# Relative-position attention, routed experts, a gated recurrence and second routed experts

A Trainium2 kernel in raw Bass, and a series of changes to it. Each change is traced through the code, then its result is given.

The kernel runs attention over four batches as 64 score steps, in an order that `plan_attention` lays out and that the gpsimd, scalar, tensor and vector engines each walk in their own loop. A step handles two heads for one 128-row tile: the tensor engine writes scores into PSUM banks 0 and 1 or 2 and 3 and the diagonal blocks into `DA` (bank 4). The vector engine merges the diagonal, adds `delta` and takes the row maximum, and the scalar engine then applies `Exp` with that maximum, negated, as bias. After attention come routing with indirect DMA, expert tiles in a ring of three, a recurrence in the `middle` list, and a second set of experts. Counting semaphores carry every order between engines, and `own()` makes the vector engine wait for its own last counted instruction.

## The inputs

The reference program's inputs, by name, type and shape:

~~~text
L0_attn_inputs: float32 [4, 512, 128]
L0_attn_ln_gamma: float32 [128]
L0_attn_ln_beta: float32 [128]
L0_attn_Wq: float32 [16, 16]
L0_attn_bq: float32 [16]
L0_attn_Wk: float32 [16, 16]
L0_attn_bk: float32 [16]
L0_attn_Wv: float32 [16, 16]
L0_attn_bv: float32 [16]
L0_attn_Wp: float32 [16, 16]
L0_attn_u_bias: float32 [8, 16]
L0_attn_v_bias: float32 [8, 16]
L0_attn_Wo: float32 [128, 128]
L0_attn_bo: float32 [128]
L0_ffn_rms_w: float32 [128]
L0_ffn_gate_w: float32 [8, 128]
L0_ffn_W1: float32 [8, 128, 512]
L0_ffn_b1: float32 [8, 512]
L0_ffn_W2: float32 [8, 512, 128]
L0_ffn_b2: float32 [8, 128]
L1_attn_W_in: float32 [128, 512]
L1_attn_b_in: float32 [512]
L1_attn_conv_w: float32 [256, 1, 3]
L1_attn_conv_b: float32 [256]
L1_attn_Wa: float32 [256, 256]
L1_attn_ba: float32 [256]
L1_attn_Wb: float32 [256, 256]
L1_attn_bb: float32 [256]
L1_attn_Wc: float32 [256, 256]
L1_attn_bc: float32 [256]
L1_attn_Wo: float32 [256, 128]
L1_attn_bo: float32 [128]
L1_attn_gamma: float32 [128]
L1_attn_beta: float32 [128]
L1_ffn_router_w: float32 [128, 14]
L1_ffn_w1: float32 [14, 128, 256]
L1_ffn_b1: float32 [14, 256]
L1_ffn_w2: float32 [14, 256, 128]
L1_ffn_b2: float32 [14, 128]
~~~

## The kernel

This version passes the check below. Parts that the changes do not touch are left out, as marked.

~~~python
from contextlib import ExitStack
import numpy as np
import concourse.bass as bass
from concourse import mybir
from concourse.alu_op_type import AluOpType as ALU
F32 = mybir.dt.float32
I32 = mybir.dt.int32
U32 = mybir.dt.uint32
ACT = mybir.ActivationFunctionType
AX = mybir.AxisListType
P = 128
B, S, D = 4, 512, 128
TB = S // P
NTOK = B * TB
H, DH = 8, 16
HG = 4
NG = H // HG
SCALE = float(D) ** -0.5
E0, F0 = 8, 512
E1, F1 = 14, 256
INNER = 256
NC = INNER // P
RING = 3
HP = 32
STEPS = B * NG * 2 * TB
def slot_tiles(experts):
    most = (B * S + experts * (P - 1)) // P
    return -(-most // RING) * RING
# ... lines 29 to 31 left out
def columns(fields):
    at, out = 0, {}
    for name, width in fields:
        out[name] = (at, width)
        at += width
    return out, at
FIELDS_A = [("ident", P), ("tri", P), ("wqT", P), ("wk0", P), ("wk1", P), ("wv", D), ("m1_0", P), ("m2_0", P),
            ("m1_1", P), ("m2_1", P), ("wp", P), ("pem", H), ("gamma", 1), ("beta", 1), ("bq", 1), ("v", 1),
            ("pmask", 2), ("bk0", 1), ("bk1", 1), ("u4", 4), ("v4", 4), ("bv", D), ("bo", D), ("wo", D)]
FIELDS_T = [("cos0", S), ("cos1", S), ("sin0", S), ("sin1", S), ("ka0", S), ("ka1", S), ("kd0", S), ("kd1", S)]
FIELDS_B = [("upper", P), ("ones", P), ("rms", D), ("gate", E0),
            ("rev0", NTOK * E0), ("run0", NTOK * E0), ("thr0", NTOK * E0), ("slot0", NT0 * E0)]
FIELDS_R = [("bo1", D), ("gamma1", 1), ("beta1", 1), ("win", 2 * INNER), ("bin", 2 * NC), ("cw", NC * 3), ("cb", NC),
# ... lines 45 to 47 left out
COL_A, WIDE_A = columns(FIELDS_A)
COL_T, WIDE_T = columns(FIELDS_T)
COL_B, WIDE_B = columns(FIELDS_B)
COL_R, WIDE_R = columns(FIELDS_R)
def plan_attention():
    jobs, plan = [], []
    def put(event):
        if event[0] == "job":
            jobs.append(event[1:])
            plan.append(("job", len(jobs) - 1))
        else:
            plan.append(event)
    per = NG * 2 * TB
    later = {}
    def at(step, *events):
        later.setdefault(step, []).extend(events)
    for e in (("stats", 0), ("job", "pem", 0), ("job", "fold", 0), ("normz", 0), ("job", "bias", 0), ("job", "zT", 0),
              ("job", "k", 0, 0), ("kb", 0, 0), ("job", "t1", 0, 0), ("job", "t2", 0, 0), ("q", 0, 0), ("job", "corr", 0)):
        put(e)
    for i in range(TB):
        put(("delta", 0, i))
    at(0, ("job", "v", 0), ("job", "k", 0, 1), ("kb", 0, 1))
    at(1, ("job", "t1", 0, 1))
    at(2, ("job", "t2", 0, 1), ("q", 0, 1))
    for b in range(1, B):
        base = per * (b - 1)
        at(base, ("stats", b))
        at(base + 1, ("normz", b))
        at(base + 3, ("job", "zT", b))
        at(base + 4, ("job", "k", b, 0), ("kb", b, 0))
        at(base + 5, ("job", "k", b, 1), ("kb", b, 1))
        at(base + 6, ("job", "v", b))
        at(base + 7, ("job", "t1", b, 0))
        at(base + 8, ("job", "t2", b, 0), ("q", b, 0))
        at(base + 9, ("job", "corr", b))
        at(base + 10, ("job", "t1", b, 1))
        at(base + 11, ("job", "t2", b, 1), ("q", b, 1))
    for m in range(1, B * NG):
        for i in range(TB):
            at(8 * m + i - 5, ("delta", m, i))
    for b in range(B):
        base = per * b
        at(base + 11, ("ctx", 2 * b))
        at(base + 12, ("job", "ctxT", 2 * b))
        at(base + 19, ("ctx", 2 * b + 1))
        at(base + 20, ("job", "ctxT", 2 * b + 1))
        at(base + 21, ("job", "cxT", b))
        at(base + 22, ("job", "out", b))
        at(base + 23, ("post", b))
        at(base + 24, ("post2", b))
        at(base + 25, ("rms", b))
        at(base + 26, ("job", "xT", b))
        at(base + 28, ("job", "logits", b))
    plan += [("score", 0), ("exp", 0, 0), ("exp", 0, 1), ("score", 1)]
    for s in range(STEPS + 2 * per):
        if s < STEPS:
            plan.append(("turn", s, 0))
        if s + 1 < STEPS:
            plan.append(("exp", s + 1, 0))
        if TB <= s < STEPS + TB:
            plan.append(("values", s // TB - 1, s % TB))
        if s + 2 < STEPS:
            plan.append(("score", s + 2))
        if s < STEPS:
            plan.append(("turn", s, 1))
        if s + 1 < STEPS:
            plan.append(("exp", s + 1, 1))
        for e in later.pop(s, []):
            put(e)
    assert not later, later
    return jobs, plan
def plan_after_experts(l, steps_of=lambda b: [("normed", b)]):
    plan = [("gather", 0), ("gather", 1), ("sum", 0)]
    for b in range(1, B + 1):
        if b + 1 < B:
            plan.append(("gather", b + 1))
        if b < B:
            plan.append(("sum", b))
        plan += steps_of(b - 1)
    return plan
def plan_recurrence():
    head = {0: [("normed", 0)], 1: [("z", 0), ("in", 0), ("normed", 1)],
            2: [("conv", 0), ("normed", 2)], 3: [("normed", 3)]}
    plan = plan_after_experts(0, lambda b: head[b])
    for b in range(B + 1):
        if b + 1 < B:
            plan += [("z", b + 1), ("in", b + 1)]
        if b < B:
            plan += [("u", b)]
        if b >= 1:
            plan += [("out", b - 1)]
# ... lines 139 to 149 left out
def build(nc, x_in, ca_in, ct_in, cb_in, cr_in, wp0_in, wp1_in, out):
# ... lines 151 to 160 left out
    xs = [nc.dram_tensor(f"slots_in_{l}", (n * P, D), F32, kind="Internal").ap() for l, n in ((0, NT0), (1, NT1))]
    ys = [nc.dram_tensor(f"slots_out_{l}", (n * P, D), F32, kind="Internal").ap() for l, n in ((0, NT0), (1, NT1))]
    x_view = x_in.rearrange("b (t p) d -> p (b t) d", p=P)
    out_view = out.rearrange("b (t p) d -> p (b t) d", p=P)
    with ExitStack() as ctx:
        def sb(name, shape, dt=F32):
            return ctx.enter_context(nc.sbuf_tensor(name, shape, dt))
        def sem(name):
            return ctx.enter_context(nc.semaphore(name))
        banks = ctx.enter_context(nc.psum_tensor("banks", [P, 8, 512], F32))
# ... lines 171 to 173 left out
        def A(name, rows=slice(None)):
            at, w = COL_A[name]
            return ca[rows, at:at + w]
        def C(name, a=0, n=None, rows=slice(None)):
            at, w = COL_B[name]
            return cb[rows, at + a:at + a + (w - a if n is None else n)]
        QW = S + 1
        WW = max(WW0, WW1)
# ... lines 182 to 185 left out
        def by_batch(width):
            nonlocal at
            v = arena1[:, at:at + 2 * NG * width].rearrange("p (r g q) -> p r g q", r=2, g=NG)
            at += 2 * NG * width
            return v
# ... lines 191 to 193 left out
        def T(name):
            at, w = COL_T[name]
            return ct[:, at:at + w]
        PJ = S + 2
        REC = NC * (2 * PJ + 5 * S * 2 + 2 * S)
# ... lines 199 to 205 left out
        def R(name, a=0, n=None, rows=slice(None)):
            at, w = COL_R[name]
            return cr2[rows, at + a:at + a + (w - a if n is None else n)]
# ... lines 209 to 257 left out
        def rec(*dims):
            n = int(np.prod(dims))
            v = arena2[:, rec_at[0]:rec_at[0] + n]
            rec_at[0] += n
            names = "abc"[:len(dims)]
            return v.rearrange(f"p ({' '.join(names)}) -> p {' '.join(names)}", **{k: d for k, d in zip(names, dims)})
# ... lines 264 to 342 left out
        DA, PT, CTX, JOB = bank[4], bank[5], bank[6], bank[7]
        NPAIR = STEPS // TB
        def pair_of(p):
            b, g, hp = p // (2 * NG), p // 2 % NG, p % 2
            return b, g, 2 * hp
# ... lines 348 to 356 left out
        def after(name, *where):
            return done[number[(name, *where)]]
        block = ctx.enter_context(nc.Block())
        @block.sync
        def _(eng):
            eng.dma_start(xa[:, 0:TB, :], x_view[:, 0:TB, :]).then_inc(s_x[0], 16)
            eng.dma_start(ca[:, :], ca_in[:, :]).then_inc(s_ca, 16)
            eng.dma_start(ct, ct_in[:, :]).then_inc(s_ct, 16)
            eng.dma_start(xa[:, TB:, :], x_view[:, TB:, :]).then_inc(s_x[1], 16)
            eng.dma_start(cb[:, :], cb_in[:, :]).then_inc(s_cb, 16)
            eng.dma_start(wp0, wp0_in[:, :]).then_inc(s_w0, 16)
            eng.wait_ge(s_set, 3)
# ... lines 369 to 373 left out
                def load(m, r):
                    eng.wait_ge(s_xT[l], m - RING + 1)
                    eng.dma_start(xt[:, r, :], xs[l][bass.ds(m * P, P), :]).then_inc(s_xload[l][r], 16)
                def store(m, r):
                    eng.wait_ge(s_yb[l], m + 1)
                    eng.dma_start(ys[l][bass.ds(m * P, P), :], yb[:, r, :]).then_inc(s_ystore[l][r], 16)
# ... lines 380 to 403 left out
        def _(eng):
# ... lines 405 to 409 left out
            eng.wait_ge(s_vset, 1)
            eng.memset(vv.rearrange("p r t (h d) -> p (r t h) d", h=H)[:, :, DH:DH + 1], 1.0).then_inc(s_vset, 1)
            eng.wait_ge(s_set, 4)
            steps = [0]
            def rsqrt(var, dst, width, scale, eps, need):
                eng.wait_ge(*need)
                if steps[0]:
                    eng.wait_ge(s_gstep, steps[0])
                eng.tensor_scalar(dst, var, scale, eps, ALU.mult, ALU.add).then_inc(s_gstep, 1)
                steps[0] += 1
                eng.wait_ge(s_gstep, steps[0])
                eng.tensor_tensor(dst, dst, half[:, 0:width], ALU.pow).then_inc(s_pow, 1)
            for e in plan:
                kind, b = e[0], e[1]
                if kind == "stats":
                    rsqrt(mv[:, 0, :, 1], rstd[:, 0, :], TB, 1.0, 1e-5, (s_var, variance[e]))
                elif kind == "normz":
                    if b:
                        eng.wait_ge(s_job, number[("zT", b - 1)] + 1)
                    eng.wait_ge(s_pow, power[("stats", b)])
                    for t in range(TB):
                        eng.tensor_scalar(z[:, t, :], xa[:, b * TB + t, :], mv[:, 0, t, 0:1], rstd[:, 0, t:t + 1],
                                          ALU.subtract, ALU.mult).then_inc(s_z, 1)
                    eng.wait_ge(s_ca, 16)
                    if b == 1:
# ... lines 435 to 443 left out
                elif kind == "q" and b:
# ... lines 445 to 450 left out
                    eng.wait_ge(s_qs, 3 * n + 1)
                    eng.tensor_scalar(t3[:, :], qa[:, r, g, 1:QW], A("pmask")[:, 0:1], None, ALU.mult).then_inc(s_qs, 1)
                    eng.tensor_scalar(qb[:, r, g, :], qa[:, r, g, 0:S], A("pmask")[:, 1:2], None, ALU.mult)\
                       .then_inc(s_qs, 1)
                    eng.wait_ge(s_qs, 3 * n + 3)
                    eng.tensor_tensor(qb[:, r, g, :], qb[:, r, g, :], t3[:, :], ALU.add).then_inc(s_q, 1)
                elif kind == "delta":
# ... lines 458 to 460 left out
                    if m:
                        eng.wait_ge(s_fixed, 8 * (m - 1) + TB + i + 1)
                    eng.tensor_tensor(delta[:, i, :, :], A("ident").unsqueeze(1).broadcast_to([P, HG, P]),
                                      corr[:, b % 2, i, g * HG:(g + 1) * HG].unsqueeze(2).broadcast_to([P, HG, P]),
                                      ALU.mult).then_inc(s_delta, 1)
                elif kind == "post":
                    rsqrt(mv[:, 1, :, 1], rstd[:, 1, :], TB, 1.0, 1e-5, (s_var, variance[e]))
                elif kind == "post2":
                    eng.wait_ge(s_pow, power[("post", b)])
                    for t in range(TB):
                        eng.tensor_scalar(xb[:, b * TB + t, :], xb[:, b * TB + t, :], mv[:, 1, t, 0:1],
                                          rstd[:, 1, t:t + 1], ALU.subtract, ALU.mult).then_inc(s_x1, 1)
                elif kind == "rms":
                    rsqrt(ssq[:, b * TB:(b + 1) * TB], rstd[:, 2, :], TB, 1.0 / D, 1e-6, (s_sq, TB * (b + 1)))
            nvar = len(variance)
            def move(l, rows_from, ready):
                eng.wait_ge(s_zs, 16 * ((NT0 + NT1) // 3))
                eng.wait_ge(*ready)
                for t in range(NTOK):
                    eng.indirect_dma_start(xs[l][:, :], bass.IndirectOffsetOnAxis(ap=pos[:, t:t + 1], axis=0),
                                           rows_from[:, t, :], None).then_inc(s_disp[l], 16)
                for r in range(RING):
                    eng.wait_ge(s_ystore[l][r], 16 * ((NT0, NT1)[l] // RING))
            def gather(l, b):
                for t in range(b * TB, (b + 1) * TB):
                    eng.indirect_dma_start(xa[:, t, :], None, ys[l][:, :],
                                           bass.IndirectOffsetOnAxis(ap=pos[:, t:t + 1], axis=0))\
                       .then_inc(s_gath[l][b], 16)
            def deviations(l, kind, b, k):
                tiles = slice(b * TB, (b + 1) * TB)
                rsqrt(mva[:, k, tiles, 1], rstda[:, k, tiles], TB, 1.0, 1e-5, (s_var, nvar + place_of[(l, kind, b)]))
            move(0, xc, (s_rt, 4))
            for kind, b in middle:
# ... lines 494 to 500 left out
                elif kind == "u":
                    for c in range(NC):
                        eng.wait_ge(s_uf, NC * b + c + 1)
                        eng.wait_ge(s_rsg, NC * b + c + 1)
                        eng.tensor_tensor(uu[:, r, c, :], uu[:, r, c, :], sg[:, r, c, :], ALU.mult).then_inc(s_u, 1)
                elif kind == "gate":
                    for c in range(NC):
                        eng.wait_ge(s_ract, 3 * (NC * b + c) + 2)
                        eng.tensor_tensor(gb[:, r, c, :], gb[:, r, c, :], uu[:, r, c, :], ALU.mult).then_inc(s_bu, 1)
                elif kind == "scan":
                    for c in range(NC):
                        eng.wait_ge(s_scan, NC * b + c + 1)
                        eng.wait_ge(s_ract, 3 * (NC * b + c) + 3)
                        eng.tensor_tensor(ga[:, r, c, :], ga[:, r, c, :], gc[:, r, c, :], ALU.mult).then_inc(s_cy, 1)
                        eng.wait_ge(s_cy, 2 * (NC * b + c) + 1)
                        eng.tensor_tensor(ga[:, r, c, :], ga[:, r, c, :], uu[:, r, c, :], ALU.add).then_inc(s_cy, 1)
# ... lines 517 to 523 left out
        def _(eng):
            for kind, *w in plan:
                if kind == "exp":
                    s, jj = w
                    r = 2 * (s % 2) + jj
                    eng.wait_ge(s_fixed, s + 1)
                    if s >= 2:
                        eng.wait_ge(s_pT, 2 * (s - 2) + jj + 1)
                    eng.activation(prob[:, r, :], bank[r], ACT.Exp, bias=nmax[:, s % 2, jj:jj + 1]).then_inc(s_exp, 1)
                elif kind == "turn":
                    s, jj = w
# ... lines 535 to 569 left out
            def router_exp(l, E, need):
                eng.wait_ge(s_rt, need)
                eng.activation(rt[1][:, 0:NTOK * E], rt[0][:, 0:NTOK * E], ACT.Exp).then_inc(s_rte, 1)
            def experts(l, nt, F, func):
                CH = F // P
                def tile(m, r, first):
                    eng.wait_ge(s_h[l], m + 1)
                    if not first:
                        eng.wait_ge(s_y[l], m - (RING - 1))
                    for c in range(CH):
                        eng.activation(hT[:, r, c * P:(c + 1) * P], bank[r][:, c * P:(c + 1) * P], func,
                                       bias=wbuf[:, r, 2 * F + c:2 * F + c + 1]).then_inc(s_act[l], 1)
# ... lines 582 to 588 left out
            for kind, b in middle:
# ... lines 590 to 604 left out
                elif kind == "conv":
                    for c in range(NC):
                        eng.wait_ge(s_conv, NC * b + c + 1)
                        if b >= 1:
                            eng.wait_ge(s_uf, NC * (b - 1) + c + 1)
                        eng.activation(sc[:, c, :], cv[:, c, :], ACT.Sigmoid, bias=R("cb", c, 1)).then_inc(s_rs, 1)
                elif kind == "gate":
                    for c in range(NC):
# ... lines 613 to 627 left out
        def _(eng):
# ... lines 629 to 631 left out
            for kind, *w in plan:
                if kind == "score":
# ... lines 634 to 645 left out
                        eng.wait_ge(*(s_q, NG * (b - 1) + g + 1) if b else (s_q0, g + 1))
                        eng.wait_ge(s_kb, NG * b + g + 1)
                    mine, split = slice(i * P, (i + 1) * P), i * P
                    def diagonal(jj):
                        rows = slice(HP * (j0 + jj), HP * (j0 + jj + 1))
                        return eng.matmul(DA[:, jj * P:(jj + 1) * P], qa[rows, r, g, mine], ka[rows, r, g, mine],
                                          start=True, stop=True)
                    def before(jj):
                        rows = slice(HP * (j0 + jj), HP * (j0 + jj + 1))
                        if i:
                            eng.matmul(bank[2 * (s % 2) + jj][:, 0:split], qa[rows, r, g, mine], ka[rows, r, g, 0:split],
                                       start=True, stop=True)
                    def behind(jj):
                        rows = slice(HP * (j0 + jj), HP * (j0 + jj + 1))
                        eng.matmul(bank[2 * (s % 2) + jj][:, split:S], qb[rows, r, g, mine], kb[rows, r, g, split:S],
                                   start=True, stop=True)
                    diagonal(0).then_inc(s_d0, 1)
                    before(1)
                    before(0)
                    behind(1)
                    behind(0)
                    eng.wait_ge(s_d0, s + 1)
                    diagonal(1).then_inc(s_score, 1)
                elif kind == "turn":
                    s, jj = w
                    eng.wait_ge(s_exp, 2 * s + jj + 1)
                    if 2 * s + jj:
                        eng.wait_ge(s_pTs, 2 * s + jj)
                    for t in range(TB):
                        mm = eng.transpose(PT[:, t * P:(t + 1) * P], prob[:, 2 * (s % 2) + jj, t * P:(t + 1) * P], ident)
                    mm.then_inc(s_pT, 1)
                elif kind == "values":
                    p, t = w
                    b, g, j0 = pair_of(p)
                    if t == 0:
                        eng.wait_ge(s_pTs, 2 * TB * (p + 1))
                        eng.wait_ge(*after("v", b))
                        if p >= 2 and j0 == 0:
                            eng.wait_ge(s_cx, p // 2)
                    for jj in range(2):
                        j = j0 + jj
                        h = g * HG + j
                        mm = eng.matmul(CTX[HP * j:HP * (j + 1), :], vv[:, b % 2, t, h * HP:(h + 1) * HP],
                                        probT[:, p % 2, jj, t, :], start=(t == 0), stop=(t == TB - 1))
                    mm.then_inc(s_pv, 1)
                elif kind == "job":
# ... lines 692 to 711 left out
                    elif name == "zT":
                        eng.wait_ge(s_z, TB * (a[0] + 1))
                        for t in range(TB):
                            mm = eng.transpose(bk[:, t * P:(t + 1) * P], z[:, t, :], ident)
# ... lines 716 to 749 left out
                    elif name == "xT":
                        eng.wait_ge(s_xn2, TB * (a[0] + 1))
                        for t in range(TB):
                            mm = eng.transpose(bk[:, t * P:(t + 1) * P], xc[:, a[0] * TB + t, :], ident)
                    elif name == "logits":
                        eng.wait_ge(*after("xT", a[0]))
                        eng.wait_ge(s_cb, 16)
                        for t in range(TB):
                            mm = eng.matmul(bk[:, t * E0:(t + 1) * E0], xnT2[:, t * P:(t + 1) * P], C("gate"),
                                            start=True, stop=True)
                    mm.then_inc(s_job, 1)
            def counts(l, E):
                eng.wait_ge(s_rt, 4 * l + 2)
                eng.matmul(bank[0][:, 0:NTOK * E], C("upper"), rt[2][:, 0:NTOK * E], start=True, stop=True)\
                   .then_inc(s_rtp, 1)
                eng.matmul(bank[1][:, 0:NTOK * E], C("ones"), rt[2][:, 0:NTOK * E], start=True, stop=True)\
                   .then_inc(s_rtp, 1)
            def experts(l, nt, F):
                CH = F // P
                def transpose(m, r, it):
                    eng.wait_ge(s_xload[l][r], (it + 1) * 16)
                    if not (isinstance(m, int) and m == 0):
                        eng.wait_ge(s_xTs[l], m)
                    eng.transpose(bank[6][:, 0:P], xt[:, r, :], ident).then_inc(s_xT[l], 1)
                def hidden(m, r, first):
                    eng.wait_ge(s_xTs[l], m + 1)
                    eng.wait_ge(s_wb[l], m + 1)
                    if not first:
                        eng.wait_ge(s_act[l], (m - (RING - 1)) * CH)
                    for c in range(CH):
                        mm = eng.matmul(bank[r][:, c * P:(c + 1) * P], wbuf[:, r, c * P:(c + 1) * P], xTs[:, r, :],
                                        start=True, stop=True)
                    mm.then_inc(s_h[l], 1)
                def result(m, r, first):
                    eng.wait_ge(s_act[l], (m + 1) * CH)
                    if not first:
                        eng.wait_ge(s_yb[l], m - (RING - 1))
                    for c in range(CH):
                        mm = eng.matmul(bank[3 + r][:, 0:D], hT[:, r, c * P:(c + 1) * P],
                                        wbuf[:, r, F + c * D:F + (c + 1) * D], start=(c == 0), stop=(c == CH - 1))
                    mm.then_inc(s_y[l], 1)
# ... lines 791 to 859 left out
        def _(eng):
            last = [None]
            tally = {}
            def count(s):
                tally[s.name] = tally.get(s.name, 0) + 1
                last[0] = (s, tally[s.name])
                return s
            def own():
                eng.wait_ge(*last[0])
            eng.wait_ge(s_ca, 16)
            eng.tensor_tensor(col[:, 0:1], A("bq"), A("v"), ALU.add).then_inc(count(s_v), 1)
            eng.tensor_tensor(col[:, 4:8], A("u4"), A("v4"), ALU.subtract).then_inc(count(s_v), 1)
            own()
            eng.tensor_copy(colB, col[:, 0:1].broadcast_to([P, P])).then_inc(count(s_v), 1)
            def stats(rows, half_, sem_out):
                own()
                for t in range(TB):
                    eng.bn_stats(st[:, t, :], rows(t)).then_inc(count(s_v), 1)
                own()
                for t in range(TB):
                    eng.bn_aggr(mv[:, half_, t, :], st[:, t, :]).then_inc(count(sem_out if t == TB - 1 else s_v), 1)
            for kind, *w in plan:
                if kind == "stats":
                    b = w[0]
                    if b < 2:
                        eng.wait_ge(s_x[b], 16)
                    stats(lambda t: xa[:, b * TB + t, :], 0, s_var)
                elif kind == "score":
                    s = w[0]
                    p, i = divmod(s, TB)
                    b, g, j0 = pair_of(p)
                    pair = banks[:, 2 * (s % 2):2 * (s % 2) + 2, :]
                    eng.wait_ge(s_score, s + 1)
                    eng.copy_predicated(pair[:, :, i * P:(i + 1) * P],
                                        A("tri").bitcast(U32).unsqueeze(1).broadcast_to([P, 2, P]),
                                        DA[:, 0:2 * P].rearrange("p (j k) -> p j k", j=2)).then_inc(count(s_diag), 1)
                    wide = min(P, S - 1 - i * P)
                    beside_ = pair[:, :, i * P + 1:i * P + 1 + wide]
                    own()
                    if j0 == 0:
                        eng.wait_ge(s_delta, TB * (NG * b + g) + i + 1)
                    eng.tensor_tensor(beside_, beside_, delta[:, i, j0:j0 + 2, 0:wide], ALU.add).then_inc(count(s_v), 1)
                    own()
                    if s >= 2:
                        eng.wait_ge(s_exp, 2 * (s - 2) + 2)
                    eng.tensor_reduce(nmax[:, s % 2, :], pair, AX.X, ALU.max, negate=True).then_inc(count(s_fixed), 1)
                elif kind == "q" and w[0] == 0:
                    g = w[1]
                    own()
                    eng.tensor_tensor(qa[:, 0, g, 0:S], t1[:, :], t2[:, :], ALU.add).then_inc(count(s_v), 1)
                    own()
                    eng.wait_ge(s_set, 4)
                    eng.tensor_scalar(t3[:, :], qa[:, 0, g, 1:QW], A("pmask")[:, 0:1], None, ALU.mult)\
                       .then_inc(count(s_v), 1)
                    own()
                    eng.scalar_tensor_tensor(out=qb[:, 0, g, :], in0=qa[:, 0, g, 0:S], scalar=A("pmask")[:, 1:2],
                                             in1=t3[:, :], op0=ALU.mult, op1=ALU.add).then_inc(count(s_q0), 1)
                elif kind == "post":
                    b = w[0]
                    stats(lambda t: xb[:, b * TB + t, :], 1, s_var)
                elif kind == "job" and jobs[w[0]][0] not in by_act:
                    k = w[0]
                    name, *a = jobs[k]
                    bk = job_bank[k]
                    if name == "xT":
                        b = a[0]
                        eng.wait_ge(s_cb, 16)
                        eng.wait_ge(s_pow, power[("rms", b)])
                        for t in range(TB):
                            eng.scalar_tensor_tensor(out=xc[:, b * TB + t, :], in0=xb[:, b * TB + t, :],
                                                     scalar=rstd[:, 2, t:t + 1], in1=C("rms"),
                                                     op0=ALU.mult, op1=ALU.mult).then_inc(count(s_xn2), 1)
                    own()
                    eng.wait_ge(s_job, k + 1)
                    if name == "pem":
                        eng.tensor_copy(pm1[:, :], bk[:, 0:H]).then_inc(count(s_outd), 1)
                    elif name == "bias":
                        eng.tensor_tensor(few[:, 0:4], bk[:, 0:4], col[:, 4:8], ALU.add).then_inc(count(s_v), 1)
                        eng.tensor_copy(few[:, 4:4 + 2 * H], bk[:, 4:4 + 2 * H]).then_inc(count(s_outd), 1)
                    elif name == "k":
                        b, g = a
                        eng.wait_ge(s_ct, 16)
                        if b >= 2:
                            eng.wait_ge(s_score, (b - 1) * NG * 2 * TB)
                            eng.wait_ge(s_kb, NG * (b - 1))
                        eng.scalar_tensor_tensor(out=ka[:, b % 2, g, :], in0=bk, scalar=A(f"bk{g}"),
                                                 in1=T(f"ka{g}"), op0=ALU.add, op1=ALU.add).then_inc(count(s_outd), 1)
                    elif name == "v":
                        if a[0] >= 2:
                            eng.wait_ge(s_pv, (a[0] - 1) * 2 * NG * TB)
                        eng.wait_ge(s_vset, 2)
                        for t in range(TB):
                            eng.tensor_tensor(vv[:, a[0] % 2, t, :].rearrange("p (h d) -> p h d", h=H)[:, :, 0:DH],
                                              bk[:, t * D:(t + 1) * D].rearrange("p (h d) -> p h d", h=H),
                                              A("bv").rearrange("p (h d) -> p h d", h=H), ALU.add)\
                               .then_inc(count(s_outd if t == TB - 1 else s_v), 1)
                    elif name == "t1":
                        b, g = a
                        n = NG * b + g
                        if n > NG:
                            eng.wait_ge(s_q, n - NG)
                        eng.scalar_tensor_tensor(out=t1[:, :], in0=bk, scalar=few[:, 2 * g:2 * g + 1],
                                                 in1=T(f"cos{g}"), op0=ALU.add, op1=ALU.mult).then_inc(count(s_outd), 1)
                    elif name == "t2":
                        b, g = a
                        n = NG * b + g
                        if n > NG:
                            eng.wait_ge(s_q, n - NG)
                        eng.scalar_tensor_tensor(out=t2[:, :], in0=bk, scalar=few[:, 2 * g + 1:2 * g + 2],
                                                 in1=T(f"sin{g}"), op0=ALU.add, op1=ALU.mult).then_inc(count(s_outd), 1)
                    elif name == "corr":
                        b = a[0]
                        if b >= 2:
                            eng.wait_ge(s_delta, TB * NG * (b - 1))
                        eng.tensor_tensor(corr[:, b % 2, :, :], bk[:, 0:TB * H].rearrange("p (t h) -> p t h", t=TB),
                                          few[:, 4 + H:4 + 2 * H].unsqueeze(1).broadcast_to([P, TB, H]), ALU.add)\
                           .then_inc(count(s_outd), 1)
                    elif name == "ctxT":
                        b, g = divmod(a[0], NG)
                        rows = bk.rearrange("p (t j d) -> p t j d", t=TB, j=HG)
                        eng.reciprocal(rinv[:, :, :], rows[:, :, :, DH]).then_inc(count(s_v), 1)
                        own()
                        if b and g == 0:
                            eng.wait_ge(s_job, number[("cxT", b - 1)] + 1)
                        eng.tensor_tensor(cxq[:, :, g * HG * DH:(g + 1) * HG * DH].rearrange("p t (j d) -> p t j d", j=HG),
                                          rows[:, :, :, 0:DH], rinv[:, :, :].unsqueeze(3).broadcast_to([P, TB, HG, DH]),
                                          ALU.mult).then_inc(count(s_outd), 1)
                    elif name == "out":
                        b = a[0]
                        eng.wait_ge(s_xbo, b + 1)
                        eng.tensor_tensor(xb[:, b * TB:(b + 1) * TB, :], bk.rearrange("p (t d) -> p t d", t=TB),
                                          xb[:, b * TB:(b + 1) * TB, :], ALU.add).then_inc(count(s_outd), 1)
                    elif name == "xT":
                        if a[0]:
                            eng.wait_ge(s_job, number[("logits", a[0] - 1)] + 1)
                        eng.tensor_copy(xnT2[:, :], bk).then_inc(count(s_outd), 1)
                    elif name == "logits":
# ... lines 997 to 999 left out
            def route(l, E, nt, width, logits):
                N = NTOK * E
                K = (C, R)[l]
                def ie(v):
                    return v[:, 0:N].rearrange("p (i e) -> p i e", e=E)
                def ei(v):
                    return v[:, 0:N].rearrange("p (e i) -> p i e", e=E)
                def over_e(v):
                    return v.unsqueeze(2).broadcast_to([P, NTOK, E])
# ... lines 1009 to 1011 left out
                own()
                eng.tensor_reduce(top, ie(logits), AX.X, ALU.max).then_inc(count(s_v), 1)
                own()
                eng.tensor_tensor(ie(rt[0]), ie(logits), over_e(top), ALU.subtract).then_inc(count(s_rt), 1)
                own()
                eng.scalar_tensor_tensor(out=rt[3][:, 0:N], in0=rt[0][:, 0:N], scalar=0.0, in1=K(f"rev{l}"),
                                         op0=ALU.is_ge, op1=ALU.mult).then_inc(count(s_v), 1)
                own()
                eng.tensor_reduce(best, ie(rt[3]), AX.X, ALU.max).then_inc(count(s_v), 1)
                own()
                eng.tensor_tensor(ei(rt[2]), ie(rt[3]), over_e(best), ALU.is_equal).then_inc(count(s_rt), 1)
                eng.wait_ge(s_rte, l + 1)
                own()
                eng.tensor_reduce(total, ie(rt[1]), AX.X, ALU.add).then_inc(count(s_v), 1)
                own()
                eng.reciprocal(weight, total).then_inc(count(s_v), 1)
# ... lines 1028 to 1033 left out
                own()
                eng.tensor_tensor(rt[4][:, 0:N], rt[4][:, 0:N], bank[1][:, 0:N], ALU.subtract).then_inc(count(s_v), 1)
                counts = rt[3][:, 0:N].rearrange("p (e i) -> p e i", e=E)[:, :, NTOK - 1:NTOK]
                eng.tensor_tensor(rt[1][:, 0:N].rearrange("p (e i) -> p e i", e=E),
# ... lines 1038 to 1042 left out
                own()
                eng.tensor_tensor_scan(upto, C("ones", 0, E), ntile, 0.0, ALU.mult, ALU.add).then_inc(count(s_v), 1)
                own()
                ends = rt[1][0:1, 0:E * NTOK]
                M = nt * E
# ... lines 1048 to 1055 left out
                eng.tensor_scalar(offs[:, 0:nt], tex[:, 0:nt], float(E - 1), float(width), ALU.min, ALU.mult)\
                   .then_inc(count(s_rt), 1)
                eng.tensor_tensor(ntile, upto, ntile, ALU.subtract).then_inc(count(s_v), 1)
                own()
                eng.scalar_tensor_tensor(out=rt[3][:, 0:N].rearrange("p (e i) -> p e i", e=E),
                                         in0=ntile.unsqueeze(2).broadcast_to([P, E, NTOK]), scalar=float(P),
                                         in1=rt[4][:, 0:N].rearrange("p (e i) -> p e i", e=E),
                                         op0=ALU.mult, op1=ALU.add).then_inc(count(s_v), 1)
                own()
                eng.tensor_tensor(rt[4][:, 0:N], rt[3][:, 0:N], rt[2][:, 0:N], ALU.mult).then_inc(count(s_v), 1)
                own()
                eng.tensor_reduce(place, ei(rt[4]), AX.X, ALU.add).then_inc(count(s_v), 1)
                own()
                eng.tensor_copy(pos[:, :], place).then_inc(count(s_rt), 1)
                own()
            def experts(l, nt, F, width, wp):
                def fetch(m, r, first):
                    off = eng.value_load(offs[0:1, bass.ds(m, 1)], min_val=0, max_val=((E0, E1)[l] - 1) * width)
                    if not first:
                        eng.wait_ge(s_y[l], m - (RING - 1))
                        eng.wait_ge(s_yb[l], m - (RING - 1))
                    eng.tensor_copy(wbuf[:, r, 0:width], wp[:, bass.ds(off, width)]).then_inc(s_wb[l], 1)
                def turned(m, r, first):
                    eng.wait_ge(s_xT[l], m + 1)
                    if not first:
                        eng.wait_ge(s_h[l], m - (RING - 1))
                    eng.tensor_copy(xTs[:, r, :], bank[6][:, 0:P]).then_inc(s_xTs[l], 1)
                def result(m, r, turn, first):
                    eng.wait_ge(s_y[l], m + 1)
                    if not first:
                        eng.wait_ge(s_ystore[l][r], turn * 16)
                    eng.wait_ge(s_wb[l], m + 1)
                    eng.tensor_tensor(yb[:, r, :], bank[3 + r][:, 0:D], wbuf[:, r, 2 * F + F // P:width], ALU.add)\
                       .then_inc(s_yb[l], 1)
# ... lines 1090 to 1103 left out
            def stats_of(rows, k, tiles):
                own()
                for t in tiles:
                    eng.bn_stats(sta[:, t, :], rows[:, t, :]).then_inc(count(s_v), 1)
                own()
                for t in tiles:
                    eng.bn_aggr(mva[:, k, t, :], sta[:, t, :]).then_inc(count(s_var if t == tiles[-1] else s_v), 1)
            def normed_of(dst, rows, k, tiles, sem_each):
                own()
                for t in tiles:
                    eng.tensor_scalar(dst(t), rows[:, t, :], mva[:, k, t, 0:1], rstda[:, k, t:t + 1],
                                      ALU.subtract, ALU.mult).then_inc(count(sem_each), 1)
            def returned(l, b, tiles):
                eng.wait_ge(s_gath[l][b], 16 * TB)
                own()
                for t in tiles:
                    eng.scalar_tensor_tensor(out=xc[:, t, :], in0=xa[:, t, :], scalar=sm[:, 4, t:t + 1],
                                             in1=xb[:, t, :], op0=ALU.mult, op1=ALU.add).then_inc(count(s_v), 1)
                stats_of(xc, 0, tiles)
            npow = len(power)
# ... lines 1124 to 1129 left out
            for kind, b in middle:
# ... lines 1131 to 1134 left out
                elif kind == "normed":
                    eng.wait_ge(s_pow, npow + place_of[(0, "sum", b)])
                    normed_of(lambda t: xc[:, t, :], xc, 0, tiles, s_v)
                    stats_of(xc, 1, tiles)
                elif kind == "z":
                    eng.wait_ge(s_pow, npow + place_of[(0, "normed", b)])
                    if b:
                        eng.wait_ge(s_turn, turn[("in", b - 1)])
# ... lines 1143 to 1164 left out
                elif kind == "u":
                    for c in range(NC):
# ... lines 1167 to 1171 left out
                        eng.scalar_tensor_tensor(out=uu[:, r, c, :], in0=cv[:, c, :], scalar=R("cb", c, 1),
                                                 in1=sc[:, c, :], op0=ALU.add, op1=ALU.mult).then_inc(count(s_uf), 1)
                elif kind == "scan":
                    for c in range(NC):
# ... lines 1176 to 1179 left out
                elif kind == "out":
                    eng.wait_ge(s_ro, b + 1)
                    own()
                    eng.scalar_tensor_tensor(out=xb[:, b * TB:(b + 1) * TB, :], in0=xc[:, b * TB:(b + 1) * TB, :],
                                             scalar=2.0, in1=bank[7][:, :].rearrange("p (t d) -> p t d", t=TB),
                                             op0=ALU.mult, op1=ALU.add).then_inc(count(s_res), 1)
                    stats_of(xb, 0, tiles)
                elif kind == "x3":
                    eng.wait_ge(s_pow, npow + place_of[(0, "out", b)])
                    normed_of(lambda t: xb[:, t, :], xb, 0, tiles, s_x3)
                elif kind == "router":
                    eng.wait_ge(s_turn, turn[(kind, b)])
                    if b:
                        eng.wait_ge(s_turn, turn[("logits", b - 1)])
                    own()
                    eng.tensor_copy(xnT2[:, :], bank[6][:, :]).then_inc(count(s_took), 1)
# ... lines 1196 to 1202 left out
            for kind, b in final:
# ... lines 1204 to 1206 left out
                elif kind == "normed":
                    eng.wait_ge(s_pow, npow + place_of[(1, "sum", b)])
                    normed_of(lambda t: xc[:, t, :], xc, 0, tiles, s_fin)
def kernel(**inputs):
# ... lines 1211 to 1217 left out
    def diagonal(w, transposed=False):
        m = np.zeros((P, P), f32)
        for h in range(H):
            m[h * DH:(h + 1) * DH, h * DH:(h + 1) * DH] = w.T if transposed else w
        return m
    def column(v):
        return np.reshape(v, (-1, 1))
    def across(v):
        return np.broadcast_to(np.reshape(v, (1, -1)), (P, v.size))
    fa = {"ident": eye, "tri": np.tril(np.ones((P, P), f32)), "wqT": diagonal(a["L0_attn_Wq"], transposed=True),
          "wp": diagonal(a["L0_attn_Wp"]), "wv": diagonal(a["L0_attn_Wv"]), "wo": a["L0_attn_Wo"],
          "bv": across(np.tile(a["L0_attn_bv"], H)),
          "gamma": column(a["L0_attn_ln_gamma"]), "beta": column(a["L0_attn_ln_beta"]),
          "bq": column(np.tile(a["L0_attn_bq"], H)), "v": column(a["L0_attn_v_bias"]),
# ... lines 1232 to 1267 left out
    def chunks(w, n):
        return w.reshape(n, P, -1).transpose(1, 0, 2).reshape(P, -1)
# ... lines 1270 to 1278 left out
    for l, (E, nt) in enumerate(((E0, NT0), (E1, NT1))):
        f = (fb, fr)[l]
        f[f"rev{l}"] = across(np.tile(np.arange(E, 0, -1), NTOK))
        f[f"run{l}"] = across(np.tile(np.arange(NTOK) > 0, E))
        f[f"thr{l}"] = across(np.tile(P * np.arange(NTOK), E))
        f[f"slot{l}"] = across(np.repeat(np.arange(nt), E))
    def packed(fields, values):
        return np.concatenate([np.asarray(values[n], f32).reshape(P, w) for n, w in fields], axis=1)
    def experts(w1, b1, w2, b2):
        E, _, F = w1.shape
        return np.concatenate([w1.transpose(1, 0, 2), w2.reshape(E, F // P, P, D).transpose(2, 0, 1, 3).reshape(P, E, -1),
                               b1.reshape(E, F // P, P).transpose(2, 0, 1), np.broadcast_to(b2[None], (P, E, D))],
                              axis=2).reshape(P, -1)
# ... lines 1292 to 1297 left out
    args = [nc.dram_tensor(n + "_in", v.shape, F32, kind="ExternalInput").ap() for n, v in arrays.items()]
    args.append(nc.dram_tensor("out", (B, S, D), F32, kind="ExternalOutput").ap())
# ... lines 1300 to 1303 left out
~~~

## The check

Each version is built for the chip and then run in the instruction-level simulator with its race detector on. The run must end, and the outputs must be finite and agree with the reference within bounds. A version can fail by a data race (a PSUM bank conflict among them), a semaphore race, a deadlock, NaN or inf, wrong values, a read of memory that it has not written, or a refusal by the build. The simulator fills memory that was never written with NaN and refuses most reads of bytes that still belong to an earlier tile.

## Change 1, to the kernel above

~~~diff
--- before.py
+++ after.py
@@ -894,7 +894,7 @@
                                         A("tri").bitcast(U32).unsqueeze(1).broadcast_to([P, 2, P]),
                                         DA[:, 0:2 * P].rearrange("p (j k) -> p j k", j=2)).then_inc(count(s_diag), 1)
                     wide = min(P, S - 1 - i * P)
-                    beside_ = pair[:, :, i * P + 1:i * P + 1 + wide]
+                    beside_ = sc[:, :, i * P + 1:i * P + 1 + wide]
                     own()
                     if j0 == 0:
                         eng.wait_ge(s_delta, TB * (NG * b + g) + i + 1)
~~~

The change makes the vector engine's `score` branch build `beside_`, the operand to which `delta` is added in place, from `sc` instead of from `pair`. Two things are to be checked: whether `sc` names, at that point, written memory holding the current step's scores, and whether the `tensor_reduce` into `nmax` and the later `Exp` read scores that include the `delta` term.

The scores of step s lie in `bank[2 * (s % 2) + jj]`, which `pair` views; `before`, `behind` and `copy_predicated` fill them. `sc` is the buffer that the scalar engine writes with `eng.activation(sc[:, c, :], cv[:, c, :], ACT.Sigmoid, ...)` under `conv`, in a loop over `middle` that stands after its loop over `plan`.

The Trainium skill's PSUM page says that the scalar engine's queue is a strict FIFO. Its first `exp` waits for `s_fixed` to reach 1, and that increment comes from the `tensor_reduce` of step 0, which stands after the add. The `Sigmoid` write is therefore behind the add. At step 0, with i = 0, the in-place add reads columns 1 to 128 of `sc` before its writer has run: a read of unwritten memory.

`tensor_reduce` still reads `pair`, and `Exp` still reads `bank[r]`. Neither is touched by the add, so the `delta` term would be missing at every step. That fault shows only in values, after the add of step 0 has already read unwritten bytes.

Verdict: it reads memory that it has not written, or goes out of bounds.

Result: the version read memory that it had not written, or went out of bounds.

~~~text
RuntimeError: Attempt to read data for sbuf tensor arena2 (id: 9) accessed memory that's uninitialized
~~~

## Change 2, to the kernel above

~~~diff
--- before.py
+++ after.py
@@ -664,7 +664,6 @@
                     before(0)
                     behind(1)
                     behind(0)
-                    eng.wait_ge(s_d0, s + 1)
                     diagonal(1).then_inc(s_score, 1)
                 elif kind == "turn":
                     s, jj = w
~~~

The change removes the tensor engine's wait on `s_d0` between the other score matmuls and `diagonal(1)`. Two things are to be checked: whether `diagonal(0)` and `diagonal(1)`, which read different row groups, are kept from writing the bank `DA` at the same time, and whether `s_score` still implies that every score matmul of the step has landed before `copy_predicated` reads `DA` and `pair`.

`HP` is 32, so at step 0, with `j0` = 0, `diagonal(0)` takes partitions 0 to 31 of `qa` and `ka`, and `diagonal(1)` takes 32 to 63. They write `DA[:, 0:128]` and `DA[:, 128:256]`, both in `bank[4]` and both on all 128 partitions. With i = 0, `before` issues nothing, and `behind(1)` and `behind(0)` go to banks 1 and 0 with no wait.

The Trainium skill's TensorE page says that matmuls on different row groups run concurrently in the array. Its PSUM page says that different row tiles may not access one bank at the same time and that software must order them, or a collision is raised. Two matmuls issued in between are no completion signal. `s_d0` is still raised, but `diagonal(1)` waits for nothing that covers `diagonal(0)`.

`s_score` is raised by the last matmul of the step. The TensorE page says that matmuls also end in program order, so `copy_predicated` is held correctly. The conflict lies between the two writers of `DA`, already at the first step.

Verdict: it fails with a data race.

Result: the version failed with a data race.

~~~text
PsumBankConflict: PSUM bank conflict (core 0): PE WRITE(banks) and the earlier PE WRITE(banks) both use PSUM bank 4, partitions 0-31, and nothing orders them: the earlier instruction is PE instruction #23 and engine PE is only synchronized with PE instructions through #22. PSUM collision: two Tensor Engine matmuls from different row tiles (stationary operands at SBUF partitions 0 and 32, tiling mode 32x128) write the same PSUM bank quadrant (partitions 0-127 and 0-127) without ordering. The PE array runs different row tiles of one tiling mode concurrently; on trn2 this is NRT error 1004 (PSUM_COLLISION) at 4 or more fp32 columns per matmul and silently wrong sums at 1-2 columns. Order the two with a semaphore wait, or put them on different banks. (neuron-cc's scheduler fences such pairs, in a pass concourse does not run; Tile serializes the accesses to each PSUM bank.)
[cut]
~~~

## Change 3, to the kernel above

~~~diff
--- before.py
+++ after.py
@@ -903,6 +903,11 @@
                     if s >= 2:
                         eng.wait_ge(s_exp, 2 * (s - 2) + 2)
                     eng.tensor_reduce(nmax[:, s % 2, :], pair, AX.X, ALU.max, negate=True).then_inc(count(s_fixed), 1)
+                elif kind == "normz" and w[0] == 0:
+                    eng.wait_ge(s_pow, power[("stats", 0)])
+                    for t in range(TB):
+                        eng.tensor_scalar(z[:, t, :], xa[:, t, :], mv[:, 0, t, 0:1], rstd[:, 0, t:t + 1],
+                                          ALU.subtract, ALU.mult).then_inc(s_z, 1)
                 elif kind == "q" and w[0] == 0:
                     g = w[1]
                     own()
@@ -914,6 +919,14 @@
                     own()
                     eng.scalar_tensor_tensor(out=qb[:, 0, g, :], in0=qa[:, 0, g, 0:S], scalar=A("pmask")[:, 1:2],
                                              in1=t3[:, :], op0=ALU.mult, op1=ALU.add).then_inc(count(s_q0), 1)
+                elif kind == "xn2":
+                    b = w[0]
+                    eng.wait_ge(s_cb, 16)
+                    eng.wait_ge(s_pow, power[("rms", b)])
+                    for t in range(TB):
+                        eng.scalar_tensor_tensor(out=xc[:, b * TB + t, :], in0=xb[:, b * TB + t, :],
+                                                 scalar=rstd[:, 2, t:t + 1], in1=C("rms"),
+                                                 op0=ALU.mult, op1=ALU.mult).then_inc(count(s_xn2), 1)
                 elif kind == "post":
                     b = w[0]
                     stats(lambda t: xb[:, b * TB + t, :], 1, s_var)
@@ -921,14 +934,6 @@
                     k = w[0]
                     name, *a = jobs[k]
                     bk = job_bank[k]
-                    if name == "xT":
-                        b = a[0]
-                        eng.wait_ge(s_cb, 16)
-                        eng.wait_ge(s_pow, power[("rms", b)])
-                        for t in range(TB):
-                            eng.scalar_tensor_tensor(out=xc[:, b * TB + t, :], in0=xb[:, b * TB + t, :],
-                                                     scalar=rstd[:, 2, t:t + 1], in1=C("rms"),
-                                                     op0=ALU.mult, op1=ALU.mult).then_inc(count(s_xn2), 1)
                     own()
                     eng.wait_ge(s_job, k + 1)
                     if name == "pem":
@@ -951,7 +956,7 @@
                         for t in range(TB):
                             eng.tensor_tensor(vv[:, a[0] % 2, t, :].rearrange("p (h d) -> p h d", h=H)[:, :, 0:DH],
                                               bk[:, t * D:(t + 1) * D].rearrange("p (h d) -> p h d", h=H),
-                                              A("bv").rearrange("p (h d) -> p h d", h=H), ALU.add)\
+                                              A("bv").rearrange("p (h d) -> p h d", h=H)[:, :, 0:DH], ALU.add)\
                                .then_inc(count(s_outd if t == TB - 1 else s_v), 1)
                     elif name == "t1":
                         b, g = a
~~~

The change adds vector-engine branches for batch 0's `normz` and for `xn2`, takes the `xc` scaling out of the `xT` job, and slices `bv` to `DH`. Two things are to be checked: whether batch 0's `z` has a single writer and `s_z` counts `TB` per batch, and whether the plan makes `xc` written and `s_xn2` raised for every `xT` transpose.

The plan holds `("normz", 0)` once, and both engines walk the plan. The gpsimd branch `kind == "normz"` runs for every b; with b = 0 it skips the wait on `zT`, waits for `s_pow`, and writes `z[:, t, :]` for four t. The new vector branch waits for the same `s_pow` count and writes the same four tiles. Neither engine waits for the other's writes of `z`, so `z` has two unordered writers.

`s_z` now gets 4 + 4 = 8 increments for batch 0. The `zT` job waits for 4, which can be two from each engine with tiles 2 and 3 unwritten, so a chip is harmed too. For batch 1 it waits for 8, already reached.

The plan goes from `("rms", b)` at `base + 25` to `("job", "xT", b)` at `base + 26`, with no `("xn2", b)` entry. The new `xn2` branch is never entered and `s_xn2` stays at 0, while the `xT` transpose waits for 4. That hang lies at step 26; the race on `z` comes first, ahead of step 0. The `bv` slice keeps all 16 columns.

Verdict: it fails with a data race.

Result: the version failed with a data race.

~~~text
RaceCondition: Single-core race (core 0)
WRITE(z) without proper synchronization with prior op WRITE(z) which is DVE instruction #13, but this WRITE is only synchronized with DVE instructions through #11.
Prior Instruction I-4444 : DVE TensorScalarPtr wait:S[s_pow]>=1 out=[dt.float32@z_set:[[512, 128], [1, 128]]] in=[dt.float32@xa_set:[[2048, 128], [1, 128]], dt.float32@mv_set:[[16, 128], [1, 1]], dt.float32@rstd_set:[[12, 128], [1, 1]]] op0=AluOpType.subtract reverse0=False op1=AluOpType.mult reverse1=False apply_transpose=False is_tensor_scalar_addr=False is_scalar_tensor_tensor=False is_tensor_tensor_scan=False negate_second_output=False  update:S[s_z]++1
[cut]
~~~
